# A change to a kernel

A Trainium2 kernel in raw Bass. Each change is traced through the code before it is run; then its result is given, and at the end why.

## The inputs

From the reference program:

~~~python
kernel_name = 'mk_adaln_ffn_d1_seqx_r4_637a3e'
_drawn_inputs = setup_inputs
def setup_inputs(seed: int=0):
    np.random.seed(seed)
    _w = jnp.asarray
    def _rec_inputs():
        import jax
        import jax.numpy as jnp
        _rk = jax.random.key(seed)
        x = -0.000125 + 0.9999 * jax.random.normal(jax.random.fold_in(_rk, 1), (32, 64, 256), jnp.float32)
        _lenS = 64 - jax.random.randint(jax.random.fold_in(_rk, 7), (32,), 0, max(1, 64 // 4) + 1, jnp.int32)
        _lenS2 = 64 - jax.random.randint(jax.random.fold_in(_rk, 8), (32,), 0, max(1, 64 // 4) + 1, jnp.int32)
        cond_1024 = jax.random.uniform(jax.random.fold_in(_rk, 11), (32, 256), jnp.float32, 0.0, 0.999927)
        return (x, cond_1024)
    x, cond_1024 = _rec_inputs()
    def _L0_cond_setup():
        import jax, jax.numpy as jnp
        import numpy as np
        DT = 0.001
        key = jax.random.key(seed)
        k1, k2 = jax.random.split(key)
        inputs = jax.random.normal(k1, (16, 512, 256), dtype=jnp.float32)
        initial_state = jax.random.uniform(k2, (16, 256), dtype=jnp.float32)
        return {'inputs': inputs, 'initial_state': initial_state}
    _L0_cond_all = _L0_cond_setup()
    _L0_cond_in = {k: v for k, v in _L0_cond_all.items() if k in ()}
    del _L0_cond_all
    def _L0_ffn_setup():
        import jax, jax.numpy as jnp
        import numpy as np
        HID, FFN, E, K = (256, 1024, 8, 2)
        CAP_FACTOR = 1.25
        key = jax.random.key(seed)
        k1, k2, k3, k4 = jax.random.split(key, 4)
        B, T = (4, 512)
        x = jax.random.normal(k1, (B, T, HID), dtype=jnp.float32)
        router_w = jax.random.normal(k2, (E, HID), dtype=jnp.float32) * 0.02
        w1 = jax.random.normal(k3, (E, HID, FFN), dtype=jnp.float32) * 0.02
        w2 = jax.random.normal(k4, (E, FFN, HID), dtype=jnp.float32) * 0.02
        return {'x': x, 'router_w': router_w, 'w1': w1, 'w2': w2}
    _L0_ffn_all = _L0_ffn_setup()
    _L0_ffn_in = {k: v for k, v in _L0_ffn_all.items() if k in ('router_w', 'w1', 'w2')}
    del _L0_ffn_all
    return {'x': x, 'cond_1024': cond_1024, 'L0_ffn_router_w': _L0_ffn_in['router_w'], 'L0_ffn_w1': _L0_ffn_in['w1'], 'L0_ffn_w2': _L0_ffn_in['w2']}
def setup_inputs(seed=0):
    import zlib
    import numpy as np
    out = dict(_drawn_inputs(seed))
    spreads = {}
    factors = {}
    for name, (base, spread) in spreads.items():
        noise = np.random.default_rng([zlib.crc32(name.encode()), seed]).standard_normal(out[name].shape)
        drawn = base * np.exp(spread * noise) if base else spread * noise
        out[name] = jnp.asarray(drawn.astype(out[name].dtype))
    for name, factor in factors.items():
        out[name] = (out[name] * factor).astype(out[name].dtype)
    return out
~~~

## The kernel

This version passes the check below. Parts that the changes do not touch are left out, as marked.

~~~python
from contextlib import ExitStack
import concourse.bass as bass
import numpy as np
from concourse import mybir
F32 = mybir.dt.float32
F32R = mybir.dt.float32r
BF16 = mybir.dt.bfloat16
I32 = mybir.dt.int32
U32 = mybir.dt.uint32
ALU = mybir.AluOpType
ACT = mybir.ActivationFunctionType
AX_X = mybir.AxisListType.X
P = 128
# ... lines 14 to 20 left out
def adaln_ffn_kernel(nc, x, cond, router_w, w1, w2, out):
    B, T, H = x.shape
    E, _, FFN = w1.shape
    N = B * T
    TILES = N // P
    BPT = P // T
    KC = H // P
# ... lines 28 to 30 left out
    ST = 2
    SLOTS = ST * P
    PAIRS = P
    HALF = PAIRS // 2
    EVENTS = P
    JM = 8
    D = E // 2
    MI = 3
    LIST = 2 * JM
    FINE = 2.0 ** -17
    X_MAX = RUN_MAX / (T * float(DT)) - 0.05
    WARM_START = 8
# ... lines 43 to 49 stand in the diff
    out_tiles = out.rearrange("(j h) t c -> (h t) j c", h=BPT)
    out_rows = out.rearrange("b t c -> (b t) c")
    x_in_rows = x.rearrange("b t c -> (b t) c")
    w1_rows = w1.rearrange("e h f -> (e h) f")
    with ExitStack() as ctx:
        def sb(name, shape, dt=F32):
            return ctx.enter_context(nc.sbuf_tensor(name, shape, dt))
        def psum(name, shape, dt=F32):
            return ctx.enter_context(nc.psum_tensor(name, shape, dt))
        def sem(name):
# ... lines 60 to 80 stand in the diff
        first_two = sb("first_two", [P, TOP_K * E])
        desc = sb("desc", [P, E])
        cond3 = sb("cond3", [3 * B, H])
        theta = sb("theta", [3 * B, H])
        theta_r = sb("theta_r", [3 * B, H])
        theta_mid = sb("theta_mid", [3 * B, H], BF16)
        theta3 = sb("theta3", [3 * B, H], BF16)
# ... lines 88 to 95 left out
        RING = 4
# ... lines 97 to 99 left out
        floors = sb("floors", [P, RING, 2, H], BF16)
        cum_r = sb("cum_r", [P, P], F32R)
        x_hi = sb("x_hi", [P, RING, 2, H], F32R)
        x_lo = sb("x_lo", [P, RING, 2, H], F32R)
        x_bound = sb("x_bound", [P, 1])
# ... lines 105 to 116 stand in the diff
        level = sb("level", [P, ST])
        picked_more = sb("picked_more", [P, ST, 2, LIST])
        info = sb("info", [P, ST, 2], BF16)
        lead = sb("lead", [P, ST])
        lead_cum = sb("lead_cum", [P, ST, P], BF16)
        lead_ones = sb("lead_ones", [P, P], BF16)
        spikes = sb("spikes", [P, ST, H], BF16)
        spikesT = sb("spikesT", [P, KC, SLOTS], BF16)
# ... lines 125 to 133 left out
        limit = sb("limit", [P, ST, TOP_K * E])
        limit_c = sb("limit_c", [P, ST, TOP_K * E])
# ... lines 136 to 142 stand in the diff
        gate1 = sb("gate1", [P, ST])
        gate2 = sb("gate2", [P, ST])
# ... lines 145 to 150 left out
        ev_info = sb("ev_info", [P, ST, E, MI], BF16)
        ev_lane = sb("ev_lane", [P, ST, E, EVENTS], BF16)
# ... lines 153 to 155 left out
        pair_map = sb("pair_map", [P, ST, E, HALF], BF16)
# ... lines 157 to 173 left out
        NV = 1 + 1 + 2 + 2 * ST * E + ST * TOP_K
        faults = sb("faults", [P, NV])
# ... lines 176 to 200 left out
        GQ = 4
        NQ = TILES // GQ
# ... lines 203 to 211 left out
        bank = [psum(f"bank{i}", [P, 512]) for i in range(8)]
        consts = sem("consts")
        masks = sem("masks")
# ... lines 215 to 221 left out
        vec = sem("vec")
        theta_set = sem("theta_set")
        theta_rest = sem("theta_rest")
# ... lines 225 to 230 left out
        zone_set = sem("zone_set")
        x_seen = sem("x_seen")
        cums = sem("cums")
        floored = sem("floored")
# ... lines 235 to 240 stand in the diff
        more_set = sem("more_set")
        lists_set = sem("lists_set")
        fetched = sem("fetched")
# ... lines 244 to 249 stand in the diff
        info_set = sem("info_set")
        lead_set = sem("lead_set")
        lead_mats = sem("lead_mats")
# ... lines 253 to 259 left out
        exps = sem("exps")
        chose = sem("chose")
# ... lines 262 to 268 stand in the diff
        info_set2 = sem("info_set2")
        mapped = sem("mapped")
# ... lines 271 to 309 left out
        h_act = sem("h_act")
        y_mm = sem("y_mm")
# ... lines 312 to 321 stand in the diff
        turned_ps = [bank[k][:, 0:KC * P].rearrange("p (k s) -> p k s", k=KC) for k in (1, 6)]
# ... lines 323 to 329 stand in the diff
        OUT = [bank[t][:, 0:H] for t in range(ST)]
        HID = [[bank[2], bank[3]], [bank[4], bank[5]]]
        Y = [bank[6][:, 0:H], bank[7][:, 0:H]]
        csum = bank[0][:, 0:KC * P].rearrange("p (k n) -> p k n", k=KC)
        logit = bank[1][:, 0:E]
        rank_ps = bank[2][:, 0:TOP_K * E]
        total_ps = bank[3][:, 0:TOP_K * E]
        def wait_floors(engine, g):
            if g in SIGN_GROUPS:
                engine.wait_ge(signed, SIGN_GROUPS.index(g) + 1)
# ... lines 340 to 373 left out
        def _(pool):
# ... lines 375 to 382 left out
            for i in range(3):
                g.affine_select(out=ident3[i * B:(i + 1) * B, :], in_=ident3[i * B:(i + 1) * B, :],
                                compare_op=ALU.not_equal, fill=1.0, base=0, pattern=[[-1, B]],
                                channel_multiplier=1).then_inc(masks, 1)
            pool.wait_ge(masks, 3)
            g.affine_select(out=cum_seq[:, :], in_=cum_seq[:, :], compare_op=ALU.is_ge, fill=0.0, base=0,
                            pattern=[[1, P]], channel_multiplier=-1).then_inc(consts, 1)
            pool.wait_ge(consts, 6)
            g.memset(cum_seq[0:T, T:P], 0.0).then_inc(masks, 1)
            g.affine_select(out=ident[:, :], in_=ident[:, :], compare_op=ALU.not_equal, fill=1.0, base=0,
                            pattern=[[-1, P]], channel_multiplier=1).then_inc(masks, 1)
            def numbers(out, pattern, base=0, step=0):
# ... lines 395 to 428 stand in the diff
            g.memset(first_two[:, :], 0.0).then_inc(consts, 1)
# ... lines 430 to 437 stand in the diff
            pool.wait_ge(far_set, 1)
            pool.wait_ge(rows_clear, 1)
            g.indirect_dma_start(
                out=x_rows[:, 0, :], out_offset=None, in_=x_in_rows[:, :],
# ... lines 442 to 448 stand in the diff
            def gather(d):
# ... lines 450 to 466 left out
            for t in range(ST):
                pool.wait_ge(out_set, t + 1)
                g.indirect_dma_start(
                    out=out_rows[:, :], out_offset=bass.IndirectOffsetOnAxis(ap=out_index[:, t:t + 1], axis=0),
# ... lines 471 to 477 stand in the diff
                for _ in range(n):
                    nc.tensor.matmul(bank[2][:, 0:4 * P], ones_b[:, :],
                                     ones_b[:, :].unsqueeze(1).to_broadcast([P, 4, P]), start=True, stop=True)
            def cumulate(g):
# ... lines 482 to 490 left out
                pe.wait_ge(theta_set, 2)
                for i in range(2):
                    j = 2 * g + i
                    mm = nc.tensor.matmul(CUM[g % 4][:, i * H:(i + 1) * H],
                                          spread[:, BPT * j:BPT * (j + 1), :].rearrange("k b t -> k (b t)"),
                                          theta3[:, :], start=False, stop=(i == 1))
                mm.then_inc(cums, 1)
            def weigh(g):
                wait_floors(pe, g)
# ... lines 500 to 506 stand in the diff
            keep_warm(WARM_START)
            pe.wait_ge(few_in, 16)
            pe.wait_ge(masks, 5)
            for k in range(KC):
                mm = nc.tensor.transpose(bank[5][:, k * E:(k + 1) * E], router_rows[:, k * P:(k + 1) * P], ident[0:E, 0:E])
            mm.then_inc(router_t, 1)
            keep_warm(3)
# ... lines 514 to 535 stand in the diff
                nc.tensor.matmul(levels_ps[t], batch_of[B:2 * B, t * P:(t + 1) * P], levels[B:2 * B, :],
                                 start=True, stop=True).then_inc(level_rows, 1)
            pe.wait_ge(more_set, 2)
            for t in range(ST):
                mm = nc.tensor.matmul(more_ps[:, t, :, :], batch_of[0:B, t * P:(t + 1) * P], more_lists[:, :], start=True, stop=True)
# ... lines 541 to 547 stand in the diff
            pe.wait_ge(info_set, 1)
            nc.tensor.matmul(lead_ps[:, 0:1], cum_tile[:, :], info[:, 0, 1:2], start=True, stop=True)
            nc.tensor.matmul(lead_ps[:, 1:2], cum_tile[:, :], info[:, 1, 1:2], start=True, stop=False)
            nc.tensor.matmul(lead_ps[:, 1:2], ones_b[:, :], info[:, 0, 1:2], start=False, stop=True).then_inc(lead_counts, 1)
            pe.wait_ge(router3_set, 1)
            for t in range(ST):
                pe.wait_ge((spikesT_out, spikesT_out2)[t], 1)
                for i, k in ((i, k) for i in range(3) for k in range(KC)):
                    mm = nc.tensor.matmul(logit_s[:, t, :], spikesT[:, k, t * P:(t + 1) * P], router3[:, i, k, :],
                                          start=(i == 0 and k == 0), stop=(i == 2 and k == KC - 1))
            mm.then_inc(logits, 1)
            keep_warm(WARM_MID[3])
            pe.wait_ge(lead_mats, ST + 1)
            pe.wait_ge(chose, 1)
            for t in range(ST):
                mm = nc.tensor.matmul(rank_ps_s[:, t, :], lead_cum[:, t, :], chosen[:, t, :], start=True, stop=(t == 0))
# ... lines 564 to 584 stand in the diff
                if d == 0:
                    pe.wait_ge(channels_set, 1)
                    pe.wait_ge(pairs_set, 1)
                for e in (2 * d, 2 * d + 1):
                    pe.wait_ge(maps_set, e + 1)
                    for t in range(ST):
                        mm = nc.tensor.matmul(MAP[d], ev_lane[:, t, e, :], ev_info[:, t, e, :],
                                              start=(n == 0), stop=(n == 2 * ST - 1))
                        n += 1
                mm.then_inc(mapped, 1)
            def take_pairs():
                pe.wait_ge(info_set2, 1)
                pe.wait_ge(pairs_mapped, E)
                for d in range(D):
                    for side in range(2):
                        at = slice(side * HALF, (side + 1) * HALF)
                        for t in range(ST):
                            mm = nc.tensor.matmul(pair_ps[at, d, :], pair_map[:, t, 2 * d + side, :], pair_info[:, t, :, 2 * d + side],
# ... lines 603 to 662 left out
            with pe.If(pe.value_load(verdict[0:1, 0:1]) != P * NV):
# ... lines 664 to 682 left out
                with pe.Fori(0, E // 2) as pair:
                    for side in range(2):
                        with pe.Fori(0, NQ) as q:
                            step = (pair * 2 + side) * NQ + q
                            pe.wait_ge(w_in[side], pair * 32 + 32)
                            for f in range(FC):
# ... lines 689 to 692 left out
                                for k in range(KC):
                                    mm = nc.tensor.matmul(bank[f % 2][:, 0:GQ * P], g_w1[:, side, k, f * P:(f + 1) * P],
# ... lines 695 to 698 left out
                            pe.wait_ge(y_add, step * GQ + 1)
                            for s in range(GQ):
                                for f in range(FC):
                                    mm = nc.tensor.matmul(bank[2 + s][:, 0:H], g_h[:, f, s * P:(s + 1) * P], g_w2[:, side, f, :],
                                                          start=(f == 0), stop=(f == FC - 1))
                            mm.then_inc(y_mm, 1)
        @block.scalar
        def _(act):
# ... lines 707 to 709 left out
            def clear_got(d):
# ... lines 711 to 721 stand in the diff
                    act.wait_ge(cums, g - RING + 1)
                nc.scalar.activation(x_hi[:, g % RING, :, :].rearrange("p j c -> p (j c)"),
                                     x_sb[:, 2 * g:2 * g + 2, :].rearrange("p j c -> p (j c)"), ACT.Relu).then_inc(rates, 1)
            def sign_floors(g):
                act.wait_ge(cums, g + 1)
                if g >= RING:
                    act.wait_ge(weighed, g - RING + 1)
# ... lines 729 to 745 stand in the diff
                for half in range(2):
# ... lines 747 to 764 stand in the diff
            nc.scalar.activation(expo[:, :, :], shifted[:, :, :], ACT.Exp).then_inc(exps, 1)
# ... lines 766 to 769 left out
            nc.scalar.activation(x_over[:, :, :].rearrange("p j c -> p (j c)"), x_sb[:, :, :].rearrange("p j c -> p (j c)"),
                                 ACT.Relu, bias=x_bound[:, 0:1], accum_out=faults[:, 0:1]).then_inc(x_seen, 1)
            def round_y(d):
# ... lines 773 to 775 left out
                nc.scalar.copy(y_hi[:, d % 2, :], y[:, d % 2, :]).then_inc(y_hi_set, 1)
# ... lines 777 to 794 left out
        def _(dve):
            v = nc.vector
            steps = [0]
            def link(ins):
                steps[0] += 1
                ins.then_inc(vec, 1)
                dve.wait_ge(vec, steps[0])
            def loose(ins):
                steps[0] += 1
                ins.then_inc(vec, 1)
            v.memset(warm[:, 0:1], 0.0).then_inc(warm_set, 1)
            v.memset(zero1[:, :], 0.0).then_inc(warm_set, 1)
# ... lines 807 to 816 stand in the diff
            link(v.tensor_scalar(theta[:, :], cond3[:, :], -1.0, HALF_ULP, ALU.add, ALU.add))
            link(v.tensor_copy(theta3[:, :], theta[:, :]))
            steps[0] += 1
            v.tensor_tensor(theta_r[:, :], theta[:, :], theta3[:, :], ALU.subtract).then_inc(vec, 1)
            dve.wait_ge(vec, steps[0])
            v.tensor_copy(theta_mid[2 * B:, :], theta_r[2 * B:, :]).then_inc(theta_rest, 1)
            dve.wait_ge(theta_rest, 1)
            v.tensor_tensor(theta3[2 * B:, :], theta_r[2 * B:, :], theta_mid[2 * B:, :], ALU.subtract).then_inc(theta_set, 1)
# ... lines 825 to 836 left out
            for g in range(XG):
# ... lines 838 to 853 left out
                if g == 3:
                    loose(v.tensor_copy(router3[:, 1, :, :], router_r[:, :, :]))
                if g == 4:
                    v.tensor_tensor(router3[:, 2, :, :], router_r[:, :, :], router3[:, 1, :, :], ALU.subtract).then_inc(router3_set, 1)
# ... lines 858 to 890 stand in the diff
            link(v.tensor_scalar(unused[:, :], list_ps[:, :, 2 * LIST], 0.0, FAR, ALU.is_equal, ALU.mult))
            v.tensor_scalar(room_left[:, :], unused[:, :], -1.0, float(CAP + 1), ALU.mult, ALU.add).then_inc(inactive_set, 1)
# ... lines 893 to 895 left out
            dve.wait_ge(vec, steps[0])
            v.tensor_tensor(chosen[:, :, :].rearrange("p t (k e) -> p t k e", k=TOP_K),
                            logit_s.unsqueeze(2).to_broadcast([P, ST, TOP_K, E]),
                            best[:, :, 0:TOP_K].unsqueeze(3).to_broadcast([P, ST, TOP_K, E]), ALU.is_equal).then_inc(chose, 1)
            dve.wait_ge(limit_set, ST)
            dve.wait_ge(chose, 1)
            loose(v.tensor_tensor(limit_c[:, :, :], limit[:, :, :], chosen[:, :, :], ALU.mult))
            dve.wait_ge(ranked, 1)
            dve.wait_ge(vec, steps[0])
            link(v.tensor_tensor(kept[:, :, :], rank_ps_s, limit_c[:, :, :], ALU.is_lt))
# ... lines 906 to 917 stand in the diff
                link(v.tensor_copy(map_got[:, d, :], MAP[d]))
                v.scalar_tensor_tensor(w1_index[:, d:d + 1], map_got[:, d, 0:1], 2 * d * H - 1 + FAR, map_got[:, d, 1:2],
                                       ALU.add, ALU.add).then_inc(indexed, 1)
            def pair_events(d):
                v.tensor_scalar(ev_pair[:, d, :], slot1[:, 0:PAIRS], map_got[:, d, 2:3], None, ALU.is_equal).then_inc(map_out, 1)
            def take_y(d):
# ... lines 924 to 926 left out
                v.tensor_scalar(y[:, d % 2, :], Y[d % 2], pair_gate[:, d:d + 1], None, ALU.mult).then_inc(y_set, 1)
            def rest_y(d):
                dve.wait_ge(y_hi_set, d + 1)
                v.tensor_tensor(y_lo[:, d % 2, :], y[:, d % 2, :], y_hi[:, d % 2, :], ALU.subtract).then_inc(y_lo_set, 1)
            make_lanes(0)
            make_lanes(1)
# ... lines 933 to 939 stand in the diff
            make_lanes(4)
# ... lines 941 to 948 left out
            v.tensor_tensor(out_index[:, :], token_no[:, :], idle_rows[:, :], ALU.add).then_inc(index_set, 1)
# ... lines 950 to 960 left out
            dve.wait_ge(vec, steps[0])
            link(v.tensor_tensor(gates[:, :, :], gates_a[:, :, :], gates_b[:, :, :], ALU.add))
            link(v.tensor_copy(pair_info[:, :, 0, :], gates[:, :, :]))
            link(v.tensor_tensor(gates_r[:, :, :], gates[:, :, :], pair_info[:, :, 0, :], ALU.subtract))
            link(v.tensor_copy(pair_info[:, :, 1, :], gates_r[:, :, :]))
            loose(v.scalar_tensor_tensor(pair_info[:, :, 3, :], slot_no[:, :].unsqueeze(2).to_broadcast([P, ST, E]), 1.0,
                                         lead[:, :].unsqueeze(2).to_broadcast([P, ST, E]), ALU.add, ALU.mult))
# ... lines 968 to 974 stand in the diff
            link(v.tensor_copy(pairs[:, :, :], pair_ps))
            link(v.tensor_tensor(pair_a[:, :], pairs[:, :, 0], pairs[:, :, 1], ALU.add))
            link(v.tensor_tensor(pair_gate[:, :], pair_a[:, :], pairs[:, :, 2], ALU.add))
            take_y(0)
            for d in range(D):
                v.tensor_scalar(to_out[:, d, :], slot1[:, :], pairs[:, d, 3:4], None, ALU.is_equal).then_inc(paired, 1)
# ... lines 981 to 1035 left out
                    def link(ins):
                        done[0] += 1
                        ins.then_inc(g_vec, 1)
                        dve.wait_ge(g_vec, j * V + done[0])
# ... lines 1040 to 1116 left out
~~~

## The check

Each version is built for the chip and then run in the instruction-level simulator with its race detector on. The run must end, and the outputs must be finite and agree with the reference within bounds. A version can fail by a data race, a semaphore race, a deadlock, NaN or inf, wrong values, a read of memory that it has not written, or a refusal by the build. The simulator fills memory that was never written with NaN and refuses most reads of bytes that still belong to an earlier tile.

## Change 1, to the kernel above

~~~diff
--- before.py
+++ after.py
@@ -43,7 +43,7 @@
     WARM = (3, 3, 3, 3)
     WARM_MID = (2, 2, 2, 1, 1, 2)
     XG = TILES // 2
-    SIGN_GROUPS = (1, 3, 5)
+    SIGN_GROUPS = (1, 3, 5, 6)
     PLAIN_GROUPS = tuple(g for g in range(XG) if g not in SIGN_GROUPS)
     GW = 2 * H
     x_tiles = x.rearrange("(j h) t c -> (h t) j c", h=BPT)
@@ -60,21 +60,21 @@
             return ctx.enter_context(nc.semaphore(name))
         cum_seq = sb("cum_seq", [P, P])
         cum_tile = sb("cum_tile", [P, P], BF16)
-        zone = sb("zone", [P, 3 * B - 2], BF16)
-        zone_half = sb("zone_half", [P, 3 * B - 2], BF16)
-        half_tri = sb("half_tri", [2 * B, 2, 2 * B])
-        slot_from = sb("slot_from", [2 * B, SLOTS])
-        slot_to = sb("slot_to", [2 * B, SLOTS])
+        zone = sb("zone", [P, P + B - 2], BF16)
+        zone_half = sb("zone_half", [P, P + B - 2], BF16)
+        tri = sb("tri", [2 * B, 2, 2, B])
+        head_row = sb("head_row", [1, P], BF16)
+        slot_neg = sb("slot_neg", [P, ST])
         channel_row = sb("channel_row", [1, H], BF16)
         fine_row = sb("fine_row", [1, H], BF16)
         middle_row = sb("middle_row", [1, H], BF16)
-        list_no = sb("list_no", [B, LIST])
-        below = sb("below", [P, 1])
+        list_no = sb("list_no", [2 * B, LIST])
         above = sb("above", [P, 1])
         ones_b = sb("ones_b", [P, P], BF16)
         odd_from = sb("odd_from", [P, 2 * E], BF16)
         ident = sb("ident", [P, P])
         ident_b = sb("ident_b", [P, P], BF16)
+        none_b = sb("none_b", [P, E], BF16)
         ident3 = sb("ident3", [3 * B, B], BF16)
         slot1 = sb("slot1", [P, SLOTS], BF16)
         slot_no = sb("slot_no", [P, ST])
@@ -105,12 +105,14 @@
         x_over = sb("x_over", [P, TILES, H], BF16)
         found = sb("found", [B, LIST])
         rest = sb("rest", [B, H])
-        lists = sb("lists", [B, 2 * LIST + 1], BF16)
+        lists = sb("lists", [2 * B, 2 * LIST + 1], BF16)
         more_lists = sb("more_lists", [B, 2 * LIST], BF16)
         signs = sb("signs", [2 * B, H], BF16)
         events = sb("events", [2 * B, 1])
         levels = sb("levels", [2 * B, H], BF16)
+        offset = sb("offset", [2 * B, 1])
         from_slot = sb("from_slot", [2 * B, SLOTS], BF16)
+        apart = sb("apart", [P, H], BF16)
         batch_of = sb("batch_of", [2 * B, SLOTS], BF16)
         own = sb("own", [P, ST, LIST])
         picked = sb("picked", [P, ST, LIST + 1])
@@ -136,7 +138,7 @@
         ties = sb("ties", [P, ST, TOP_K])
         kept = sb("kept", [P, ST, TOP_K * E])
         routed = sb("routed", [P, ST, E], BF16)
-        placed_at = sb("placed_at", [P, ST, 2, E])
+        event_at = sb("event_at", [P, ST, E])
         places = sb("places", [P, ST, 2 * E])
         top_sum = sb("top_sum", [P, ST])
         top_inv = sb("top_inv", [P, ST])
@@ -235,6 +237,8 @@
         signed = sem("signed")
         weighed = sem("weighed")
         events_set = sem("events_set")
+        window_set = sem("window_set")
+        positions_set = sem("positions_set")
         levels_set = sem("levels_set")
         offsets = sem("offsets")
         counts_set = sem("counts_set")
@@ -244,6 +248,9 @@
         fetched_more = sem("fetched_more")
         level_rows = sem("level_rows")
         spiked = sem("spiked")
+        spiked2 = sem("spiked2")
+        level_set = sem("level_set")
+        apart_set = sem("apart_set")
         turned_s = sem("turned_s")
         spikesT_out = sem("spikesT_out")
         spikesT_out2 = sem("spikesT_out2")
@@ -262,7 +269,7 @@
         ranked = sem("ranked")
         routes = sem("routes")
         placed = sem("placed")
-        placed_set = sem("placed_set")
+        placed2 = sem("placed2")
         channels_set = sem("channels_set")
         pairs_set = sem("pairs_set")
         maps_set = sem("maps_set")
@@ -312,10 +319,11 @@
         y_add = sem("y_add")
         out_done = sem("out_done")
         CUM = [bank[i] for i in (0, 1, 2, 6)]
-        q2_ps = bank[3][0:2 * B, 0:H]
+        q4_ps = bank[3][:, 0:H]
         q_ps = bank[3][0:B, 0:H]
         q_act_ps = bank[3][B:2 * B, 0:H]
-        offset_ps = bank[4][0:2 * B, 0:2]
+        offset_ps = bank[4][0:2 * B, 0:1]
+        end_ps = bank[5][0:2 * B, 0:1]
         list_ps = bank[5][:, 64:64 + ST * (2 * LIST + 1)].rearrange("p (t i) -> p t i", t=ST)
         more_ps = bank[7][:, 32:32 + ST * 2 * LIST].rearrange("p (t q i) -> p t q i", t=ST, q=2)
         levels_ps = [bank[k][:, 0:H] for k in (0, 3)]
@@ -323,7 +331,8 @@
         lead_ps = bank[3][:, 0:ST]
         logit_s = bank[7][:, 0:ST * E].rearrange("p (t e) -> p t e", t=ST)
         rank_ps_s = bank[5][:, 0:ST * 2 * E].rearrange("p (t e) -> p t e", t=ST)
-        place_ps = bank[4][:, 128:128 + ST * 2 * E].rearrange("p (t e) -> p t e", t=ST)
+        pair_place_ps = bank[4][:, 128:128 + ST * E].rearrange("p (t e) -> p t e", t=ST)
+        event_place_ps = bank[5][:, 160:160 + ST * E].rearrange("p (t e) -> p t e", t=ST)
         pair_ps = bank[0][:, 32:32 + PI * D].rearrange("p (d i) -> p d i", d=D)
         verdict_ps = bank[6][0:1, 0:1]
         MAP = [bank[i][:, 0:MI] for i in (0, 1, 6, 7)]
@@ -395,34 +404,31 @@
                 return g.iota(out, pattern, base=base, channel_multiplier=step,
                               allow_small_or_imprecise_dtypes=True)
             numbers(channel_row[:, :], [[1, H]]).then_inc(consts, 1)
-            g.memset(below[:, :], -0.5).then_inc(masks, 1)
             g.memset(above[:, :], 2.0 ** -60).then_inc(masks, 1)
             pool.wait_ge(consts, 7)
             g.tensor_scalar(fine_row[:, :], channel_row[:, :], FINE, 0.0, ALU.mult, ALU.add).then_inc(masks, 1)
             g.memset(middle_row[:, :], float(T // 2)).then_inc(masks, 1)
-            g.memset(half_tri[:, :, :], 0.5).then_inc(consts, 1)
+            g.memset(tri[:, 0, :, :], -1.0).then_inc(consts, 1)
+            g.memset(tri[:, 1, :, :], 1.0).then_inc(consts, 1)
             numbers(slot1[:, :], [[1, SLOTS]], 1).then_inc(slot1_set, 1)
-            numbers(list_no[:, :], [[1, LIST]], 0, H // 2).then_inc(masks, 1)
-            numbers(lists[:, 2 * LIST:2 * LIST + 1], [[0, 1]], T, T).then_inc(masks, 1)
-            g.memset(more_lists[:, LIST:LIST + 1], 1.0).then_inc(masks, 1)
-            g.memset(picked[:, :, LIST:LIST + 1], 1.0).then_inc(masks, 1)
-            pool.wait_ge(consts, 8)
+            numbers(list_no[:, :], [[-1, LIST]]).then_inc(masks, 1)
+            numbers(slot_neg[:, :], [[-P, ST]], step=-1).then_inc(masks, 1)
+            g.memset(lists[:, :], 0.0).then_inc(consts, 1)
+            pool.wait_ge(consts, 10)
+            numbers(lists[0:B, 2 * LIST:2 * LIST + 1], [[0, 1]], T, T).then_inc(masks, 1)
+            pool.wait_ge(masks, 11)
+            for i in range(2):
+                g.affine_select(out=tri[B:2 * B, i, :, :], in_=tri[B:2 * B, i, :, :], compare_op=ALU.is_ge, fill=0.0,
+                                base=i - 1, pattern=[[0, 2], [1, B]], channel_multiplier=-1).then_inc(masks, 1)
             pool.wait_ge(masks, 13)
-            for i in range(2):
-                g.affine_select(out=half_tri[B:2 * B, i, :].rearrange("p (u b) -> p u b", u=2),
-                                in_=half_tri[B:2 * B, i, :].rearrange("p (u b) -> p u b", u=2), compare_op=ALU.is_ge, fill=0.0,
-                                base=i - 1, pattern=[[0, 2], [1, B]], channel_multiplier=-1).then_inc(masks, 1)
-            for u in range(2):
-                at = slice(u * B, (u + 1) * B)
-                numbers(slot_from[at, :], [[1, SLOTS]], 1, -(H // 2)).then_inc(masks, 1)
-                numbers(slot_to[at, :], [[1, SLOTS]], 1 - H // 2, -(H // 2)).then_inc(masks, 1)
-            pool.wait_ge(masks, 19)
             g.affine_select(out=cum_tile[:, :], in_=cum_tile[:, :], compare_op=ALU.is_ge, fill=0.0, base=0,
                             pattern=[[1, P]], channel_multiplier=-1).then_inc(masks, 1)
             g.affine_select(out=ident_b[:, :], in_=ident_b[:, :], compare_op=ALU.not_equal, fill=1.0, base=0,
                             pattern=[[-1, P]], channel_multiplier=1).then_inc(masks, 1)
             g.memset(odd_from[:, :], 0.0).then_inc(consts, 1)
             g.memset(x_bound[:, :], -X_MAX).then_inc(masks, 1)
+            g.memset(more_lists[:, LIST:LIST + 1], 1.0).then_inc(masks, 1)
+            g.memset(picked[:, :, LIST:LIST + 1], 1.0).then_inc(masks, 1)
             numbers(far_index[:, :], [[0, 1]], N).then_inc(far_set, 1)
             numbers(slot_no[:, :], [[P, ST]], step=1).then_inc(masks, 1)
             numbers(desc[:, :], [[-1, E]], E).then_inc(masks, 1)
@@ -430,8 +436,8 @@
             g.memset(faults[:, 1:4], 0.0).then_inc(masks, 1)
             g.memset(ev_info[:, :, 0:E:2, 1], -FAR).then_inc(masks, 1)
             g.memset(ev_info[:, :, 1:E:2, 1], float(H) - FAR).then_inc(masks, 1)
-            pool.wait_ge(consts, 10)
-            g.memset(odd_from[:, 1:E:2], HALF / P / 2).then_inc(masks, 1)
+            pool.wait_ge(consts, 12)
+            g.memset(odd_from[:, 1:E:2], HALF / P).then_inc(masks, 1)
             g.memset(first_two[:, 0:1], 1.0).then_inc(masks, 1)
             g.memset(first_two[:, E + 1:E + 2], 1.0).then_inc(masks, 1)
             g.memset(x_rows[:, :, :], 0.0).then_inc(rows_clear, 1)
@@ -442,7 +448,11 @@
                 in_offset=bass.IndirectOffsetOnAxis(ap=far_index[:, 0:1], axis=0),
                 bounds_check=N - 1, oob_is_err=False, compute_op=ALU.bypass).then_inc(far_in, 16)
             pool.wait_ge(counts_set, 1)
-            g.tensor_tensor(more_lists[:, 0:LIST], found[:, :], lists[:, 0:LIST], ALU.subtract).then_inc(more_set, 1)
+            g.tensor_tensor(more_lists[:, 0:LIST], found[:, :], lists[0:B, 0:LIST], ALU.subtract).then_inc(more_set, 1)
+            pool.wait_ge(lead_set, 1)
+            for t in range(ST):
+                g.tensor_scalar(lead_cum[:, t, :], cum_tile[:, :], lead[:, t:t + 1], None, ALU.mult).then_inc(lead_mats, 1)
+            g.tensor_scalar(lead_ones[:, :], ones_b[:, :], lead[:, 0:1], None, ALU.mult).then_inc(lead_mats, 1)
             pool.wait_ge(info_set, 1)
             g.tensor_scalar(ev_info[:, :, :, 0], info[:, :, 0].unsqueeze(2).to_broadcast([P, ST, E]), 1.0 / FINE, 1.0,
                             ALU.mult, ALU.add).then_inc(channels_set, 1)
@@ -471,7 +481,7 @@
                     in_=ffn_out[:, t, :], in_offset=None, bounds_check=N - 1, oob_is_err=False,
                     compute_op=ALU.bypass).then_inc(added, 16)
             pool.wait_ge(added, 16 * ST)
-        MASKS = 30
+        MASKS = 26
         @block.tensor
         def _(pe):
             def keep_warm(n):
@@ -500,7 +510,7 @@
                 part = zone_half if g in SIGN_GROUPS else zone
                 for i in range(2):
                     at = B - 2 - BPT * (2 * g + i)
-                    mm = nc.tensor.matmul(q2_ps, part[:, at:at + 2 * B], floors[:, g % RING, i, :],
+                    mm = nc.tensor.matmul(q4_ps, part[:, at:at + P], floors[:, g % RING, i, :],
                                           start=False, stop=(g == XG - 1 and i == 1))
                 mm.then_inc(weighed, 1)
             pe.wait_ge(ones_set, 1)
@@ -514,22 +524,23 @@
             for g in range(XG):
                 cumulate(g)
                 if g == 0:
-                    pe.wait_ge(masks, MASKS)
-                    pe.wait_ge(zone_set, 2 * BPT)
-                    nc.tensor.matmul(q2_ps, ones_b[0:1, 0:2 * B], fine_row[:, :], start=True, stop=False)
-                    nc.tensor.matmul(q2_ps, ones_b[0:1, 0:2 * B], middle_row[:, :], start=False, stop=False)
+                    pe.wait_ge(masks, 8)
+                    pe.wait_ge(zone_set, 2 * BPT + 1)
+                    nc.tensor.matmul(q4_ps, head_row[:, :], fine_row[:, :], start=True, stop=False)
+                    nc.tensor.matmul(q4_ps, ones_b[0:1, :], middle_row[:, :], start=False, stop=False)
                 if g:
                     weigh(g - 1)
             weigh(XG - 1)
             keep_warm(WARM_MID[0])
+            pe.wait_ge(masks, MASKS)
             pe.wait_ge(events_set, 1)
-            for i in range(2):
-                mm = nc.tensor.matmul(offset_ps[:, i:i + 1], half_tri[B:2 * B, i, :], events[B:2 * B, :], start=True, stop=True)
-            mm.then_inc(offsets, 1)
+            for i, at in enumerate((offset_ps, end_ps)):
+                nc.tensor.matmul(at, tri[B:2 * B, i, :, :], events[B:2 * B, :], start=True, stop=True).then_inc(offsets, 1)
             keep_warm(WARM_MID[1])
+            pe.wait_ge(positions_set, 1)
             pe.wait_ge(lists_set, 1)
             for t in range(ST):
-                mm = nc.tensor.matmul(list_ps[:, t, :], batch_of[0:B, t * P:(t + 1) * P], lists[:, :], start=True, stop=True)
+                mm = nc.tensor.matmul(list_ps[:, t, :], batch_of[:, t * P:(t + 1) * P], lists[:, :], start=True, stop=True)
             mm.then_inc(fetched, 1)
             pe.wait_ge(levels_set, 1)
             for t in range(ST):
@@ -541,7 +552,7 @@
             mm.then_inc(fetched_more, 1)
             keep_warm(WARM_MID[2])
             for t in range(ST):
-                pe.wait_ge(spiked, t + 1)
+                pe.wait_ge((spiked, spiked2)[t], 1)
                 for k in range(KC):
                     mm = nc.tensor.matmul(turned_ps[t][:, k, :], spikes[:, t, k * P:(k + 1) * P], ident_b[:, :], start=True, stop=True)
                 mm.then_inc(turned_s, 1)
@@ -564,21 +575,22 @@
                 if t:
                     mm = nc.tensor.matmul(rank_ps_s[:, t, :], lead_ones[:, :], chosen[:, 0, :], start=False, stop=True)
             mm.then_inc(ranked, 1)
-            nc.tensor.matmul(place_ps[:, 0, :], ones_b[:, :], odd_from[:, :], start=True, stop=False)
             keep_warm(WARM_MID[4])
             pe.wait_ge(routes, 1)
             for t in range(ST):
+                nc.tensor.matmul(event_place_ps[:, t, :], cum_tile[:, :], routed[:, t, :], start=True, stop=False)
+                for u in range(ST):
+                    nc.tensor.matmul(event_place_ps[:, t, 1:E:2], ones_b[:, :], routed[:, u, 0:E:2],
+                                     start=False, stop=False, skip_group_check=True)
+                mm = nc.tensor.matmul(event_place_ps[:, t, :], ones_b[:, :], routed[:, 0, :] if t else none_b[:, :],
+                                      start=False, stop=True)
+            mm.then_inc(placed, 1)
+            for t in range(ST):
+                nc.tensor.matmul(pair_place_ps[:, t, :], ones_b[:, :], odd_from[:, 0:E], start=True, stop=False)
                 if t:
-                    nc.tensor.matmul(place_ps[:, t, :], ones_b[:, :], odd_from[:, :], start=True, stop=False)
-                    nc.tensor.matmul(place_ps[:, t, 0:E], lead_ones[:, :], routed[:, 0, :], start=False, stop=False, skip_group_check=True)
-                    nc.tensor.matmul(place_ps[:, t, E:2 * E], ones_b[:, :], routed[:, 0, :], start=False, stop=False, skip_group_check=True)
-                for u in range(ST):
-                    nc.tensor.matmul(place_ps[:, t, E + 1::2], ones_b[:, :], routed[:, u, 0:E:2],
-                                     start=False, stop=False, skip_group_check=True)
-                nc.tensor.matmul(place_ps[:, t, 0:E], lead_cum[:, t, :], routed[:, t, :], start=False, stop=False, skip_group_check=True)
-                nc.tensor.matmul(place_ps[:, t, E:2 * E], cum_tile[:, :], routed[:, t, :], start=False, stop=False, skip_group_check=True)
-                mm = nc.tensor.matmul(place_ps[:, t, :], ones_b[:, :], odd_from[:, :], start=False, stop=True)
-            mm.then_inc(placed, 1)
+                    nc.tensor.matmul(pair_place_ps[:, t, :], lead_ones[:, :], routed[:, 0, :], start=False, stop=False)
+                mm = nc.tensor.matmul(pair_place_ps[:, t, :], lead_cum[:, t, :], routed[:, t, :], start=False, stop=True)
+            mm.then_inc(placed2, 1)
             keep_warm(WARM_MID[5])
             def make_map(d):
                 n = 0
@@ -711,11 +723,9 @@
                 nc.scalar.copy(w1_got[:, d, :], zero1[:, 0:1].to_broadcast([P, FFN])).then_inc(cleared, 1)
             act.wait_ge(warm_set, 2)
             clear_got(0)
-            clear_got(1)
-            act.wait_ge(theta_rest, 1)
-            nc.scalar.copy(theta3[B:2 * B, :], theta_r[B:2 * B, :]).then_inc(theta_set, 1)
             act.wait_ge(masks, 5)
             nc.scalar.copy(cum_r[:, :], cum_seq[:, :]).then_inc(cum_r_set, 1)
+            clear_got(1)
             def take_rates(g):
                 act.wait_ge(x_in[g], 16)
                 if g >= RING:
@@ -729,17 +739,23 @@
                 nc.scalar.activation(floors[:, g % RING, :, :].rearrange("p j c -> p (j c)"), CUM[g % 4][:, 0:GW],
                                      ACT.Sign, bias=above[:, 0:1]).then_inc(signed, 1)
             take_rates(0)
+            act.wait_ge(theta_rest, 1)
+            nc.scalar.copy(theta3[B:2 * B, :], theta_r[B:2 * B, :]).then_inc(theta_set, 1)
             take_rates(1)
-            act.wait_ge(masks, MASKS)
+            act.wait_ge(masks, 6)
             for g in range(2, XG):
                 take_rates(g)
                 if g - 1 in SIGN_GROUPS:
                     sign_floors(g - 1)
             nc.scalar.activation(warm[:, 1:2], warm[:, 0:1], ACT.Exp).then_inc(warmed, 1)
             act.wait_ge(weighed, XG)
-            nc.scalar.activation(signs[B:2 * B, :], q_act_ps, ACT.Sign, bias=below[B:2 * B, 0:1],
+            nc.scalar.activation(signs[B:2 * B, :], q_act_ps, ACT.Sign,
                                  accum_out=events[B:2 * B, 0:1]).then_inc(events_set, 1)
             nc.scalar.activation(levels[B:2 * B, :], q_act_ps, ACT.Copy, bias=1.0).then_inc(levels_set, 1)
+            act.wait_ge(masks, MASKS)
+            act.wait_ge(window_set, 1)
+            nc.scalar.activation(lists[B:2 * B, LIST:2 * LIST], list_no[B:2 * B, :], ACT.Identity,
+                                 bias=offset[B:2 * B, :]).then_inc(positions_set, 1)
             def gelu(d):
                 if d >= 2:
                     act.wait_ge(y_ready, d - 1)
@@ -747,18 +763,17 @@
                     act.wait_ge(h_ready, 2 * d + half + 1)
                     nc.scalar.activation(hT[:, d % 2, half * CH:(half + 1) * CH, :].rearrange("p f n -> p (f n)"),
                                          HID[d % 2][half][:, 0:CH * PAIRS], ACT.Gelu, scale=SPIKE).then_inc(h_done, 1)
-            act.wait_ge(turned_s, 1)
-            nc.scalar.copy(spikesT[:, :, 0:P], turned_ps[0]).then_inc(spikesT_out, 1)
-            act.wait_ge(lead_set, 1)
-            for t in range(ST):
-                nc.scalar.activation(lead_cum[:, t, :], cum_tile[:, :], ACT.Copy, scale=lead[:, t:t + 1]).then_inc(lead_mats, 1)
-            nc.scalar.activation(lead_ones[:, :], ones_b[:, :], ACT.Copy, scale=lead[:, 0:1]).then_inc(lead_mats, 1)
+            act.wait_ge(level_rows, ST)
+            act.wait_ge(level_set, 1)
+            nc.scalar.activation(apart[:, :], levels_ps[1], ACT.Square, scale=-1.0, bias=level[:, 1:2]).then_inc(apart_set, 1)
+            act.wait_ge(apart_set, 1)
+            nc.scalar.activation(spikes[:, 1, :], apart[:, :], ACT.Relu, scale=-1.0, bias=1.0).then_inc(spiked2, 1)
+            act.wait_ge(turned_s, ST)
+            nc.scalar.copy(spikesT[:, :, P:2 * P], turned_ps[1]).then_inc(spikesT_out2, 1)
             act.wait_ge(inactive_set, 2)
             for t in range(ST):
                 nc.scalar.activation(limit[:, t, :], first_two[:, :], ACT.Identity, scale=inactive[:, t:t + 1],
                                      bias=room_left[:, t:t + 1]).then_inc(limit_set, 1)
-            act.wait_ge(placed_set, 1)
-            nc.scalar.copy(ev_info[:, :, :, 2], placed_at[:, :, 0, :]).then_inc(pairs_set, 1)
             clear_got(2)
             clear_got(3)
             act.wait_ge(shift_set, 1)
@@ -807,10 +822,13 @@
             loose(v.memset(carry_f[:, :], 1.0))
             loose(v.memset(zone[:, :], 0.0))
             loose(v.memset(zone_half[:, :], 0.0))
+            loose(v.memset(head_row[:, :], 0.0))
             dve.wait_ge(vec, steps[0])
             for row, col in ((0, B - 2), (T, B - 1)):
                 v.memset(zone[row:row + T, col:col + B + 1:B], 1.0).then_inc(zone_set, 1)
                 v.memset(zone_half[row:row + T, col:col + B + 1:B], 0.5).then_inc(zone_set, 1)
+            v.memset(head_row[:, 0:B], 1.0).then_inc(zone_set, 1)
+            loose(v.memset(none_b[:, :], 0.0))
             dve.wait_ge(masks, 3)
             loose(v.tensor_scalar(spread[:, :, :], ident3[:, :].unsqueeze(2).to_broadcast([3 * B, B, T]), SPIKE, None, ALU.mult))
             dve.wait_ge(small_in, 3 * 16)
@@ -858,33 +876,33 @@
             dve.wait_ge(weighed, XG)
             link(v.max(found[:, 0:JM], q_ps))
             link(v.match_replace(rest[:, :], found[:, 0:JM], q_ps, -1.0))
+            dve.wait_ge(masks, MASKS)
+            dve.wait_ge(offsets, 2)
+            v.tensor_copy(offset[:, :], offset_ps).then_inc(window_set, 1)
+            v.tensor_scalar(from_slot[:, :], slot1[0:2 * B, :], offset_ps, 0.0, ALU.add, ALU.is_gt).then_inc(window_set, 1)
             link(v.max(found[:, JM:LIST], rest[:, :]))
-            v.tensor_copy(lists[:, 0:LIST], found[:, :]).then_inc(counts_set, 1)
-            dve.wait_ge(masks, MASKS)
+            v.tensor_copy(lists[0:B, 0:LIST], found[:, :]).then_inc(counts_set, 1)
+            dve.wait_ge(window_set, 2)
+            v.scalar_tensor_tensor(batch_of[:, :], slot1[0:2 * B, :], end_ps, from_slot[:, :], ALU.is_le, ALU.mult).then_inc(lists_set, 1)
+            loose(v.tensor_scalar(faults[0:B, 2:3], end_ps[0:B, :], -float(SLOTS), None, ALU.add))
             dve.wait_ge(counts_set, 1)
-            v.tensor_tensor(more_lists[:, LIST + 1:2 * LIST], lists[:, 1:LIST], lists[:, 0:LIST - 1], ALU.is_lt).then_inc(more_set, 1)
-            dve.wait_ge(offsets, 1)
-            link(v.tensor_scalar(from_slot[:, :], slot_from[:, :], offset_ps[:, 0:1], None, ALU.is_gt))
-            v.tensor_scalar(lists[:, LIST:2 * LIST], list_no[:, :], offset_ps[0:B, 0:1], None, ALU.add)
-            v.scalar_tensor_tensor(batch_of[:, :], slot_to[:, :], offset_ps[:, 1:2], from_slot[:, :], ALU.is_le, ALU.mult).then_inc(lists_set, 1)
-            loose(v.tensor_tensor(faults[0:B, 2:3], offset_ps[0:B, 1:2], slot_to[0:B, SLOTS - 1:SLOTS], ALU.subtract))
-            loose(v.tensor_scalar(faults[B:2 * B, 3:4], events[B:2 * B, 0:1], 0.5, float(H // 2 - LIST), ALU.mult, ALU.add))
+            v.tensor_tensor(more_lists[:, LIST + 1:2 * LIST], lists[0:B, 1:LIST], lists[0:B, 0:LIST - 1], ALU.is_lt).then_inc(more_set, 1)
             dve.wait_ge(fetched, 1)
-            link(v.tensor_tensor(own[:, :, :], list_ps[:, :, LIST:2 * LIST], slot_no[:, :].unsqueeze(2).to_broadcast([P, ST, LIST]),
+            link(v.tensor_tensor(own[:, :, :], list_ps[:, :, LIST:2 * LIST], slot_neg[:, :].unsqueeze(2).to_broadcast([P, ST, LIST]),
                                  ALU.is_equal))
             link(v.tensor_tensor(picked[:, :, 0:LIST], list_ps[:, :, 0:LIST], own[:, :, :], ALU.mult))
-            link(v.tensor_reduce(level[:, :], picked[:, :, :], AX_X, ALU.add))
-            for t in range(ST):
-                dve.wait_ge(level_rows, t + 1)
-                v.tensor_scalar(spikes[:, t, :], levels_ps[t], level[:, t:t + 1], None, ALU.is_equal).then_inc(spiked, 1)
+            v.tensor_reduce(level[:, :], picked[:, :, :], AX_X, ALU.add).then_inc(level_set, 1)
+            dve.wait_ge(level_set, 1)
+            dve.wait_ge(level_rows, 1)
+            v.tensor_scalar(spikes[:, 0, :], levels_ps[0], level[:, 0:1], None, ALU.is_equal).then_inc(spiked, 1)
             dve.wait_ge(fetched_more, 1)
             link(v.tensor_tensor(picked_more[:, :, :, :], more_ps, own[:, :, :].unsqueeze(2).to_broadcast([P, ST, 2, LIST]), ALU.mult))
             with nc.allow_low_precision("one term of a row is not zero, and it has at most eight bits"):
                 v.tensor_reduce(info[:, :, :], picked_more[:, :, :, :], AX_X, ALU.add).then_inc(info_set, 1)
-            dve.wait_ge(turned_s, ST)
-            v.tensor_copy(spikesT[:, :, P:2 * P], turned_ps[1]).then_inc(spikesT_out2, 1)
             dve.wait_ge(info_set, 1)
             v.tensor_copy(lead[:, :], info[:, :, 1]).then_inc(lead_set, 1)
+            dve.wait_ge(turned_s, 1)
+            v.tensor_copy(spikesT[:, :, 0:P], turned_ps[0]).then_inc(spikesT_out, 1)
             link(v.scalar_tensor_tensor(token_no[:, :], list_ps[:, :, 2 * LIST], 1.0, level[:, :], ALU.add, ALU.subtract))
             dve.wait_ge(lead_counts, 1)
             v.scalar_tensor_tensor(inactive[:, :], lead_ps, -1.0, token_no[:, :], ALU.add, ALU.subtract).then_inc(inactive_set, 1)
@@ -906,12 +924,14 @@
             v.tensor_tensor(routed[:, :, :], kept[:, :, 0:E], kept[:, :, E:2 * E], ALU.add).then_inc(routes, 1)
             dve.wait_ge(placed, 1)
             dve.wait_ge(routes, 1)
-            v.tensor_tensor(placed_at[:, :, :, :], place_ps.rearrange("p t (q e) -> p t q e", q=2),
-                            routed[:, :, :].unsqueeze(2).to_broadcast([P, ST, 2, E]), ALU.mult).then_inc(placed_set, 1)
-            dve.wait_ge(placed_set, 1)
+            loose(v.tensor_tensor(event_at[:, :, :], event_place_ps, routed[:, :, :], ALU.mult))
+            at_events = steps[0]
+            dve.wait_ge(placed2, 1)
+            v.tensor_tensor(ev_info[:, :, :, 2], pair_place_ps, routed[:, :, :], ALU.mult).then_inc(pairs_set, 1)
+            dve.wait_ge(vec, at_events)
             def make_lanes(e):
                 for t in range(ST):
-                    ins = v.tensor_scalar(ev_lane[:, t, e, :], slot1[:, 0:EVENTS], placed_at[:, t, 1, e:e + 1], None, ALU.is_equal)
+                    ins = v.tensor_scalar(ev_lane[:, t, e, :], slot1[:, 0:EVENTS], event_at[:, t, e:e + 1], None, ALU.is_equal)
                 ins.then_inc(maps_set, 1)
             def make_index(d):
                 dve.wait_ge(mapped, d + 1)
@@ -933,7 +953,9 @@
             make_lanes(2)
             make_index(0)
             make_lanes(3)
-            loose(v.tensor_copy(places[:, :, :], place_ps))
+            loose(v.tensor_copy(places[:, :, 0:E], pair_place_ps))
+            loose(v.tensor_copy(places[:, :, E:2 * E], event_place_ps))
+            loose(v.tensor_scalar(faults[B:2 * B, 3:4], events[B:2 * B, 0:1], -float(LIST), None, ALU.add))
             v.tensor_tensor(shifted[:, :, :], best[:, :, 0:TOP_K], best[:, :, 0].unsqueeze(2).to_broadcast([P, ST, TOP_K]),
                             ALU.subtract).then_inc(shift_set, 1)
             pair_events(0)
@@ -968,7 +990,7 @@
             v.tensor_tensor(pair_info[:, :, 2, :], gates_r[:, :, :], pair_info[:, :, 1, :], ALU.subtract).then_inc(info_set2, 1)
             for e in range(E):
                 for t in range(ST):
-                    ins = v.tensor_scalar(pair_map[:, t, e, :], slot1[:, e % 2 * HALF:(e % 2 + 1) * HALF], placed_at[:, t, 0, e:e + 1],
+                    ins = v.tensor_scalar(pair_map[:, t, e, :], slot1[:, e % 2 * HALF:(e % 2 + 1) * HALF], ev_info[:, t, e, 2:3],
                                           None, ALU.is_equal)
                 ins.then_inc(pairs_mapped, 1)
             dve.wait_ge(pair_mm, 1)
~~~

### Trace

1. Hunks, in order.
- `SIGN_GROUPS` gains group 6.
- `zone` and `zone_half` widen to 158 columns. `tri`, `head_row`, `slot_neg`, `none_b`, `offset`, `apart` and `event_at` are new; `lists` grows to 64 rows.
- New semaphores: `window_set`, `positions_set`, `spiked2`, `level_set`, `apart_set`, `placed2`.
- PSUM: `q4_ps` is bank 3, `offset_ps` bank 4, `end_ps` bank 5; the places split into bank 4 (pair) and bank 5 (event).
- Pool: constants rebuilt, `MASKS` = 26, the `lead_cum` work arrives.
- PE: head row, offsets, list matmul over 64 rows, split places.
- ACT: reordered start, positions, spikes of tile 1.
- DVE: window, lists, spikes of tile 0, events, places.

2. Does `masks` reach 26? Through `ident`: 5. `above` 6, `fine_row` 7, `middle_row` 8, `list_no` 9, `slot_neg` 10, last column of `lists` 11, `tri` 13, `cum_tile` 14, `ident_b` 15, `x_bound` 16, `more_lists` 17, `picked` 18, `slot_no` 19, `desc` 20, `faults` 21, `ev_info` 23, `odd_from` 24, `first_two` 26. The total fits. PE's early wait of 8 covers `fine_row` and `middle_row`; ACT's wait of 6 covers `above`. `consts`: `channel_row` 7, `tri` 8 and 9, `lists` 10, `odd_from` 11, `first_two` 12, matching the waits of 10 and 12.

3. Sign group 6: the ACT loop calls `sign_floors(g - 1)` for g up to 7, so groups 1, 3, 5, 6 are signed and `signed` reaches 4, which `wait_floors` asks for. At g = 6 it waits `cums` 7 and `weighed` 3, both reachable. The DVE half of that loop is left out.

4. `part[:, at:at + P]`: `at` runs 30 down to 0, the end is at most 158, the exact width. Column 30 lands at row 30 - at, column 62 at that row plus 32. `zone_set` receives 2 + 2 + 1 = 5 = `2 * BPT + 1`. `head_row` is zeroed before `dve.wait_ge(vec, steps[0])`, then its first 32 columns become 1. Rows 32 to 63 thus hold plain integers, so `Sign` without the -0.5 bias gives 0 or 1 and `events` is a plain count.

5. `tri`: for i = 0 the condition b - 1 - p >= 0 keeps -1, so `offset_ps` is minus the events before a batch. For i = 1, p <= b keeps 1, so `end_ps` is the inclusive total. `slot1 + offset > 0` and `slot1 <= end` give the window. Positions are -l - offset, compared with -(128t + p). Bf16 is exact to 256, and a larger position cannot round below 256, so no slot up to 255 matches falsely. Rows 0:32 of `lists` are zero in the position columns, so the 64-row sum adds nothing extra.

6. Is each part of `lists` ready at the list matmul? ACT's rows come under `positions_set`; DVE's copy precedes `batch_of`, whose completion raises `lists_set`, on an in-order engine. `batch_of` follows `dve.wait_ge(window_set, 2)`, which covers `from_slot`. ACT waits `MASKS` and `window_set` before using `offset`. This closes.

7. Banks, now that `end_ps` is `bank[5][0:2 * B, 0:1]` and `list_ps` is `bank[5][:, 64:...]`. Which DVE reads of `end_ps` precede PE's list matmuls? The first is `batch_of`, which raises `lists_set`. The second follows it: `loose(v.tensor_scalar(faults[0:B, 2:3], end_ps[0:B, :], -float(SLOTS), None, ALU.add))`. PE's path is `pe.wait_ge(positions_set, 1)`, `pe.wait_ge(lists_set, 1)`, then writes to `list_ps[:, 0, :]` on all 128 partitions. Nothing makes PE wait for the faults read: its increment goes to `vec`, on which PE does not wait in the printed lines between.

8. Does anything else hold PE back? `positions_set` comes from ACT after the first `window_set` increment, ahead of the faults read. `lists_set` is raised just before that read starts. So PE writing bank 5, quadrant 0, can meet DVE reading bank 5, quadrant 0. The columns are different, 0 against 64 to 129, but the Trainium skill's PSUM page makes bank × quadrant the unit: a TensorE write and a VectorE read there at once raise `PSUM_COLLISION`, even at disjoint columns. Formerly the same faults read used bank 4 while the lists went to bank 5, so the hazard is new. Both are released by the same completion, so overlap is likely.

9. Spikes: the ACT read of `levels_ps[1]` in bank 3 must precede `lead_ps` in the same bank. PE waits `(spiked, spiked2)[1]` before `info_set`, and `spiked2` follows `apart_set`; closed. `Relu(1 - d*d)` is 1 only where integer d is 0. The `spikesT` halves swap engines but keep their semaphores by tile.

10. Pool's `lead_cum` uses SBUF only and raises `lead_mats` 3 times, `ST + 1`. `lead_set` comes from DVE without needing later Pool work, so no cycle arises.

11. Places: event sums go to bank 5 after `routes`, hence after DVE's `kept` read of bank 5. DVE reads them after `placed` while PE writes bank 4; different banks. Odd columns get 128 × 0.5 = 64 once. `none_b` is zeroed early. The first lane compare waits `vec` at `at_events`. The bf16 scalar `ev_info[:, t, e, 2:3]` is legal for VectorE by the skill's scalar rule, and its values up to 128 are exact; the linked gate operations come before it.

12. Weighing: counts, values and other handoffs hold on the printed lines. One fault stands: the unordered read of `end_ps` beside the writes of `list_ps` in bank 5. It depends on the checker treating the bank, not only bytes, as the conflict unit. The forecast is a data race by PSUM bank conflict; if the bytes alone are compared, the version should pass.

Verdict before the run: it fails with a data race (chance of passing: 42 in 100).

### Result

The version failed with a data race.

~~~text
PsumBankConflict: PSUM bank conflict (core 0): PE WRITE(bank5) and the earlier DVE READ(bank5) both use PSUM bank 5, partitions 0-31, and nothing orders them: the earlier instruction is DVE instruction #44 and engine PE is only synchronized with DVE instructions through #43.
Prior Instruction I-1159 : DVE TensorScalarPtr out=[dt.float32@faults_set+2:[[40, 32], [1, 1]]] in=[dt.float32@bank5_set:[[512, 32], [1, 1]], -256] op0=AluOpType.add reverse0=False op1=AluOpType.bypass reverse1=False apply_transpose=False is_tensor_scalar_addr=False is_scalar_tensor_tensor=False is_tensor_tensor_scan=False negate_second_output=False  update:S[vec]++1
Current Instruction I-377 :  PE Matmult wait:S[lists_set]>=1 out=[dt.float32@bank5_set+64:[[512, 128], [1, 33]]] in=[dt.bfloat16@lists_set:[[33, 64], [1, 33]], dt.bfloat16@batch_of_set:[[256, 64], [1, 128]]] start_tensor_calc=True stop_tensor_calc=True tile_size=(64, 128) tile_position=(0, 0) 
~~~

## Trying a fix

Steps 7 and 8 found it: DVE #44, I-1159, is the `faults[0:B, 2:3]` read of `end_ps`; PE's I-377 waits `lists_set`, raised by `batch_of`, so it is synchronized only through #43. Reading before `batch_of` puts that read under the existing handoff.

~~~diff
--- before.py
+++ after.py
@@ -884,6 +884,6 @@
             v.tensor_copy(lists[0:B, 0:LIST], found[:, :]).then_inc(counts_set, 1)
             dve.wait_ge(window_set, 2)
+            loose(v.tensor_scalar(faults[0:B, 2:3], end_ps[0:B, :], -float(SLOTS), None, ALU.add))
             v.scalar_tensor_tensor(batch_of[:, :], slot1[0:2 * B, :], end_ps, from_slot[:, :], ALU.is_le, ALU.mult).then_inc(lists_set, 1)
-            loose(v.tensor_scalar(faults[0:B, 2:3], end_ps[0:B, :], -float(SLOTS), None, ALU.add))
             dve.wait_ge(counts_set, 1)
             v.tensor_tensor(more_lists[:, LIST + 1:2 * LIST], lists[0:B, 1:LIST], lists[0:B, 0:LIST - 1], ALU.is_lt).then_inc(more_set, 1)
~~~

Both reads of `end_ps` now come no later than the instruction that raises `lists_set`, so PE's wait covers them. `offsets` 2 and `MASKS` already precede the moved line, and the counts on `vec` and `lists_set` keep their totals. No new wait arises, hence no new deadlock. The remaining risk is a second fault in the later bank 5 places or the swapped `spikes` work, which the stopped run may not have reached. Chance of passing: 80 in 100.

The patched version passed the check.

The run confirms that reading `end_ps` for `faults[0:B, 2:3]` ahead of `batch_of` removes the fault and that no second one shows in this check; the patched version was not run on a chip. The patch cures the fault with existing semaphores. Alternatively, and not tried, that read could stay after `batch_of`, outside `loose`, and raise `lists_set` in place of `vec`, with PE waiting for 2.

## Why change 1 failed

Two engines may not use one PSUM bank and 32-partition quadrant unordered, disjoint columns included: the PSUM page's rule. Earlier, the same kind of faults read also followed the `lists_set` increment, but `offset_ps` lay in bank 4, which the list matmuls do not touch.

The result could also be wrong on a chip (not run): that page says an actual overlap raises `PSUM_COLLISION` and colliding reads mostly return wrong data, here a value stored in `faults`.

The trace in hindsight. The forecast was right. Steps 7 and 8 decided it. The result settles step 12's doubt, "It depends on the checker treating the bank": columns 0 and 64 to 96 still conflicted. The patched version passed, which agrees with step 12's "One fault stands".

Step 5 has one sign slip: `offset` already holds minus the earlier events, and `bias=offset[B:2 * B, :]` adds it to `list_no`, so positions are -l + offset, not "-l - offset"; the comparison with -(128t + p) still holds. Step 4's "Rows 32 to 63 thus hold plain integers" rests partly on left-out lines, since the DVE code for the unsigned groups' floors is not printed. Step 8's "overlap is likely" is timing that no run shows, and so is its "raised just before that read starts": no wait stands between `batch_of` and that read, so the code does not fix which comes first.

To carry over. When a small PSUM result moves to another bank, list every reader of it, including a side read placed after the semaphore increment, and check that the next access by another engine to that bank and 32-partition quadrant is ordered after the last one, even at disjoint columns.
